# A change to a kernel

A Trainium2 kernel in raw Bass. Each change is traced through the code before it is run; then its result is given, and at the end why.

## The inputs

From the reference program:

~~~python
kernel_name = 'mk_flamingo_gated_d4_seqx_r8_309f21'
~~~

The reference program's inputs, by name, type and shape:

~~~text
x: float32 [2, 512, 128]
ctx_1024: float32 [2, 77, 128]
mask_Bx1xSxS2_if1: int32 [2, 1, 512, 77]
g_xattn: float32 [4]
g_ffn: float32 [4]
L0_xattn_w_sim: float32 [384]
L0_xattn_b_sim: float32 [1]
L0_xattn_W_qv: float32 [512, 128]
L0_xattn_b_qv: float32 [128]
L0_ffn_w1_shared: float32 [128, 512]
L0_ffn_w2_shared: float32 [512, 128]
L0_ffn_w1_routed: float32 [8, 128, 512]
L0_ffn_w2_routed: float32 [8, 512, 128]
L0_ffn_w_router: float32 [128, 8]
L1_xattn_Wq: float32 [128, 1024]
L1_xattn_Wk: float32 [128, 1024]
L1_xattn_Wv: float32 [128, 1024]
L1_xattn_Wo: float32 [1024, 128]
L1_ffn_w1: float32 [512, 128]
L1_ffn_b1: float32 [512]
L1_ffn_w2: float32 [128, 512]
L1_ffn_b2: float32 [128]
L2_xattn_Wq: float32 [128, 128]
L2_xattn_Wk: float32 [128, 128]
L2_xattn_Wv: float32 [128, 128]
L2_xattn_Wo: float32 [128, 128]
L2_xattn_bo: float32 [128]
L2_ffn_w_gate: float32 [512, 128]
L2_ffn_w_up: float32 [512, 128]
L2_ffn_w_down: float32 [128, 512]
L3_xattn_Wq: float32 [128, 128]
L3_xattn_bq: float32 [128]
L3_xattn_Wk: float32 [128, 128]
L3_xattn_bk: float32 [128]
L3_xattn_Wv: float32 [128, 128]
L3_xattn_bv: float32 [128]
L3_ffn_Wr: float32 [128, 8]
L3_ffn_br: float32 [8]
L3_ffn_W1: float32 [8, 128, 512]
L3_ffn_b1: float32 [8, 512]
L3_ffn_W2: float32 [8, 512, 128]
L3_ffn_b2: float32 [8, 128]
~~~

## The kernel

This version passes the check below. Parts that the changes do not touch are left out, as marked.

~~~python
from contextlib import ExitStack
import numpy as np
import concourse.bass as bass
from concourse import mybir
ALU = mybir.AluOpType
ACT = mybir.ActivationFunctionType
F32 = mybir.dt.float32
BF16 = mybir.dt.bfloat16
F32R = mybir.dt.float32r
I32 = mybir.dt.int32
U32 = mybir.dt.uint32
AX = mybir.AxisListType.X
P = 128
B, SEQ, D = 2, 512, 128
TB = SEQ // P
T = B * TB
R = 77
E = 8
FF = 512
C = FF // P
H = 16
HR = H * R
CH = -(-HR // P)
# ... lines 24 to 38 left out
MAGIC = 1.5 * 2.0 ** 23
MASKED = -(2.0 ** 100)
QP = 127.0
LAYERS = ["L0x", "L0f", "L1x", "L1f", "L2x", "L2f", "L3x", "L3f"]
class Ring:
    def __init__(self, banks, full, free, keys):
        self.banks, self.full_sems, self.free_sems = banks, full, free
        self.use = {k: (i % len(banks), i // len(banks)) for i, k in enumerate(keys)}
        assert len(self.use) == len(keys)
    def bank(self, key):
        return self.banks[self.use[key][0]]
    def full(self, key):
        return self.full_sems[self.use[key][0]]
    def free(self, key):
        return self.free_sems[self.use[key][0]]
# ... lines 54 to 57 left out
    def filled(self, key):
        return self.full(key), self.use[key][1] + 1
    def freed(self, key):
        return self.free(key), self.use[key][1] + 1
def bank_keys():
# ... lines 63 to 90 left out
    for layer in ("L1x", "L2x"):
        t += [("lnT", layer, b) for b in range(B)]
# ... lines 93 to 109 left out
    s += [(w, n) for n in range(T) for w in ("gate", "up")]
    t += [("guT", n) for n in range(T)]
    o += [("L2f", b) for b in range(B)]
    t += [("lnT", "L3x", b) for b in range(B)]
    s += [("s3", b) for b in range(B)]
# ... lines 115 to 121 stand in the diff
def program(nc, a, out):
    ctx = ExitStack()
    with ctx:
        def sb(name, shape, dt=F32):
            return ctx.enter_context(nc.sbuf_tensor(name, shape, dt))
        def sem(name):
            return ctx.enter_context(nc.semaphore(name))
# ... lines 129 to 139 left out
        experts = sb("experts", [P, E + 1, 2, FF])
# ... lines 141 to 143 left out
        fw1 = sb("fw1", [P, FF])
# ... lines 145 to 148 left out
        fw_gu = sb("fw_gu", [P, 2, FF])
# ... lines 150 to 155 left out
        ident = sb("ident", [P, P])
        identb = sb("identb", [P, P], BF16)
        ones = sb("ones", [P, P])
        iota8 = sb("iota8", [P, E])
        iotaj = sb("iotaj", [P, NB])
        before = sb("before", [P, P], BF16)
# ... lines 162 to 167 stand in the diff
        cb0 = sb("cb0_row", [1, B * R])
        m1 = sb("m1", [P, B, HR])
        n1 = sb("n1", [P, B, CH, D])
# ... lines 171 to 178 left out
        fw1q = sb("fw1q", [P, FF], BF16)
        fw2q = sb("fw2q", [P, C, D], BF16)
        guq = sb("guq", [P, 2, FF], BF16)
# ... lines 182 to 190 left out
        lnT = sb("lnT", [P, T, P])
        lnTf = lnT[:, :, :].rearrange("p t n -> p (t n)")
        att_all = sb("att_all", [P, B * TB * (R + P)])
        att = att_all[:, 0:B * TB * R].rearrange("p (b t r) -> p b t r", b=B, t=TB)
# ... lines 195 to 200 left out
        wb0 = sb("wb0", [P, B, D])
# ... lines 202 to 216 left out
        hT = sb("hT", [P, 2, C, TB * P])
# ... lines 218 to 221 left out
        xqT = sb("xqT", [P, T * P], BF16)
        hmax = sb("hmax", [P, B * C + 2])
        hall = sb("hall", [1, 2])
# ... lines 225 to 231 stand in the diff
        top3i = sb("top3i", [1, B, 8], U32)
        b1s = sb("b1s", [P, B, C])
        pr = sb("pr", [P, 3, HR])
        prT = sb("prT", [P, 2, CH, P])
# ... lines 236 to 246 stand in the diff
        o2T = hqT
        w1s = prodT
        w2s = acc[:, :, :, :].rearrange("p b t d -> p b (t d)")
        ctxTf = ctxT[:, :, :].rearrange("p b r -> p (b r)")
        ex_flat = experts[:, :, :, :].rearrange("p e w n -> p (e w n)")
        b1_flat = b1_3[:, :, :].rearrange("p e c -> p (e c)")
        xs = pr[:, :, :].rearrange("p n c -> p (n c)")[:, 0:NB * W].rearrange("p (j d) -> p j d", j=NB)
        back = xs.bitcast(U32)
        prTf = prT[:, :, :, :].rearrange("p n c k -> p (n c k)")
        xgT = prTf[:, 0:2 * 4 * P].rearrange("p (g n) -> p g n", g=2)
        hb = prTf[:, 2 * 4 * P:2 * 4 * P + 3 * C * P].rearrange("p (n c k) -> p n c k", n=3, c=C)
        gy = ex_flat[:, 0:K2 * T * D].rearrange("p (k t d) -> p k t d", k=K2, t=T)
        ysb = acc[:, 0, :, :]
        lnk = prTf[:, 0:T * W].rearrange("p (t d) -> p t d", t=T)
        lnk1 = prTf[:, T * W:2 * T * W].rearrange("p (t d) -> p t d", t=T)
        past = acc[:, 1, 0:2, :].rearrange("p a d -> p (a d)")[:, 0:NB * E].rearrange("p (j e) -> p j e", j=NB)
        nT = pr[:, 1:1 + B, :]
# ... lines 264 to 270 stand in the diff
        s_keys, t_keys, o_keys = bank_keys()
        def ring(name, part, keys):
            return Ring(part, [sem(f"{name}{i}_full") for i in range(len(part))],
                        [sem(f"{name}{i}_free") for i in range(len(part))], keys)
        S = ring("S", banks[0:4], s_keys)
        TR = ring("T", banks[4:6], t_keys)
        O = ring("O", banks[6:8], o_keys)
        xg = nc.dram_tensor("xg", (NB * P, W), F32, kind="Internal").ap()
        yt = nc.dram_tensor("yt", (K2 * T * P + NB * P, D), F32, kind="Internal").ap()
        DMAS = {"x0": 1, "x1": 1, "ctx": 3, "gates": 2, "l0x": 4, "wk1": 1, "l1x": 3, "l2x": 2, "l3x": 3, "mask": 1,
                "l1f": 4, "l2f": 2, "l3f": 6, "shared": 2}
        ld_sem = {n: sem("loaded_" + n) for n in DMAS}
        def loaded(name):
            return ld_sem[name], 16 * DMAS[name]
# ... lines 285 to 309 left out
        att_ready = sem("att_ready")
# ... lines 311 to 319 left out
        amax_ready = sem("amax_ready")
        s1_ready = sem("s1_ready")
        hq_ready = sem("hq_ready")
# ... lines 323 to 331 stand in the diff
        def ln_done(layer, b):
            return ln_ready, 2 * LAYERS.index(layer) + b + 1
        def var_done(layer, b):
            return var_ready, 2 * LAYERS.index(layer) + b + 1
        def lnT_done(layer, b):
            return TR.freed(("lnT", layer, b))
# ... lines 338 to 344 left out
        def _(sp):
            def ld(name, dst, src):
                sp.dma_start(dst, src).then_inc(ld_sem[name], 16)
            xr = a["x"].rearrange("b (t p) d -> p (b t) d", p=P)
            ld("x0", x[:, 0:TB, :], xr[:, 0:TB, :])
            ld("x1", x[:, TB:T, :], xr[:, TB:T, :])
            ld("l0x", wqv0[:, :, :], a["wqv0"])
            ld("wk1", wkv1[:, 0, :], a["wk1"])
            ld("mask", mask[:, :, :], a["mask"].rearrange("b (t p) r -> p (b t) r", p=P))
            ld("l0x", bqv0[:, :], a["bqv0"].partition_broadcast(P))
            ld("l0x", w_router[:, :], a["w_router"])
            ld("l1x", wkv1[:, 1, :], a["wv1"])
            ld("l1x", wqT1[:, :, :], a["wqT1"])
            ld("l1x", wo1[:, :, :], a["wo1"])
            ld("l2x", w2x[:, :, :], a["w2x"])
            ld("l2x", bo2[:, :], a["bo2"].partition_broadcast(P))
# ... lines 361 to 371 left out
            sp.wait_ge(zero_ready, 1)
# ... lines 373 to 377 left out
            def weights(j):
                if j >= NW:
                    sp.wait_ge(*O.filled(("dn", j - NW)))
                e = sp.value_load(eid[0:1, j:j + 1], min_val=0, max_val=E - 1)
                sp.dma_start(experts[:, j % NW, :, :].rearrange("p w n -> p (w n)"),
                             a["w12_0"][bass.ds(e * P, P), :]).then_inc(w_loaded[j % NW], 16)
            sp.wait_ge(eid_ready, 1)
            for j in range(1 + T // 2):
                if j > 0:
                    sp.wait_ge(scattered[j - 1], 16 * 2 * K2)
                weights(j)
            sp.wait_ge(*TR.filled(("n1", B - 1, len(TCH) - 1)))
            for g, (j0, j1) in enumerate(GRP):
                sp.dma_start(xs[:, j0:j1, :],
# ... lines 392 to 394 left out
            sp.wait_ge(*O.filled(("dn", NB - 1)))
            for i in range(4):
                sp.wait_ge(y_stored[i], 16 * len(range(i, NB, 4)))
            for b in range(B):
                for k in range(K2):
                    r = k * T * P + b * SEQ
                    sp.dma_start(gy[:, k, b * TB:b * TB + TB, :],
                                 yt[r:r + SEQ, :].rearrange("(t p) d -> p t d", p=P)).then_inc(y_back[b], 16)
            sp.wait_ge(*ln_done("L1x", B - 1))
# ... lines 404 to 415 stand in the diff
            pool.dma_start(gates[:, 4:8], a["g_ffn"].partition_broadcast(P)).then_inc(ld_sem["gates"], 16)
            pool.memset(minus_half[:, :], -0.5).then_inc(pool_step, 1)
            pool.memset(ident[:, :], 0.0).then_inc(pool_step, 1)
# ... lines 419 to 424 stand in the diff
                pool.iota(rows[:, :, D:W].bitcast(I32), pattern=[[P, T], [0, W - D]], base=k * T * P,
                          channel_multiplier=1)
            pool.wait_ge(pool_step, 3)
            pool.affine_select(out=ident[:, :], in_=ident[:, :], compare_op=ALU.not_equal, fill=1.0,
# ... lines 429 to 435 left out
            pool.tensor_copy(identb[:, :], ident[:, :]).then_inc(const_ready, 1)
# ... lines 437 to 448 left out
            pool.wait_ge(att_ready, B)
# ... lines 450 to 453 left out
            def add_bias(layer, bias, gate):
# ... lines 455 to 459 left out
                for b in range(B):
                    rows = x[:, b * TB:b * TB + TB, :]
                    pool.wait_ge(*ln_done(layer, b))
                    pool.tensor_tensor(rows, rows, bias[:, :].unsqueeze(1).to_broadcast([P, TB, D]),
                                       ALU.add).then_inc(biased, 1)
            def normalise(layer):
                for n in range(T):
                    pool.wait_ge(p_recip, T * (layer == "L2x") + n + 1)
                    v = pr4[n % 4].rearrange("p (h r) -> p h r", h=H)
                    pool.tensor_tensor(v, v, psums[:, n % 4, 1, :].unsqueeze(2).to_broadcast([P, H, R]),
                                       ALU.mult).then_inc(p_ready, 1)
            pool.wait_ge(*loaded("l0x"))
# ... lines 472 to 476 left out
            for t in range(T):
                for k, rows in enumerate((lnk, lnk1)):
                    pool.indirect_dma_start(out=xg, out_offset=bass.IndirectOffsetOnAxis(ap=pos[:, k, t:t + 1], axis=0),
                                            in_=rows[:, t, :], in_offset=None).then_inc(scattered[t // 2], 16)
# ... lines 481 to 489 left out
            pool.wait_ge(*loaded("l2x"))
# ... lines 491 to 496 left out
        def _(act):
            def copy_out(ring_, key, dst, src):
                act.wait_ge(*ring_.filled(key))
                act.activation(dst, src, ACT.Copy).then_inc(ring_.free(key), 1)
            def copy_chunks(key, dst, c0, c1):
                bank = TR.bank(key)
                act.wait_ge(*TR.filled(key))
# ... lines 504 to 509 left out
                ins.then_inc(TR.free(key), 1)
# ... lines 511 to 518 left out
            act.wait_ge(*loaded("gates"))
            act.activation(G[:, :], gates[:, :], ACT.Tanh).then_inc(gates_ready, 1)
# ... lines 521 to 531 left out
            for b in range(B):
                act.wait_ge(*S.freed(("sim", b)))
                act.activation(att[:, b, :, :], att[:, b, :, :], ACT.Exp).then_inc(att_exp, 1)
# ... lines 535 to 567 left out
            act.wait_ge(*loaded("l3x"))
            act.wait_ge(*S.filled("k3"))
            act.activation(k3T[:, :], S.bank("k3")[:, 0:B * R], ACT.Identity, bias=b3x[:, 1:2]).then_inc(S.free("k3"), 1)
            for b in range(B):
                for i, (c0, c1) in enumerate(TCH):
                    copy_chunks(("n1", b, i), n1[:, b, :, :], c0, c1)
                if b == 0:
                    act.wait_ge(*S.filled("m3"))
                    act.activation(cb3[:, :], S.bank("m3")[0:1, B * R:2 * B * R], ACT.Copy)
                    act.activation(m3[:, :], S.bank("m3")[:, 0:B * R], ACT.Copy).then_inc(S.free("m3"), 1)
                    copy_out(S, "v3", v3[:, :, :], S.bank("v3")[0:R, 0:B * D].rearrange("r (b d) -> r b d", b=B))
            def shared(b):
                for c in range(C):
                    key = ("sh", b, c)
                    act.wait_ge(*S.filled(key))
                    act.activation(hT[:, b, c, :], S.bank(key)[:, :], ACT.Silu).then_inc(S.free(key), 1)
# ... lines 584 to 593 left out
            for j in range(NB):
# ... lines 595 to 600 left out
                act.activation(hb[:, j % 3, :, :], S.bank(key)[:, :].rearrange("p (c k) -> p c k", c=C),
                               ACT.Silu).then_inc(S.free(key), 1)
# ... lines 603 to 635 left out
            for b in range(B):
                for c in range(C):
                    key = ("h1", b, c)
                    act.wait_ge(*S.filled(key))
                    act.activation(hT[:, b, c, :], S.bank(key)[:, :], ACT.Gelu, bias=wsc[:, 4 + c:5 + c],
                                   scale=wsc[:, 2:3]).then_inc(S.free(key), 1)
# ... lines 642 to 644 left out
            for n in range(T + 2):
                if n < T:
                    act.wait_ge(tscale_ready, n // TB + 1)
                    if n >= 2:
                        act.wait_ge(*S.freed(("up", n - 2)))
                    act.wait_ge(*S.filled(("gate", n)))
                    act.activation(silu[:, n % 2, :], S.bank(("gate", n))[:, :], ACT.Silu,
                                   scale=tsc[:, 2, n:n + 1]).then_inc(S.free(("gate", n)), 1)
                if n == T - 1:
                    load_table(6, ACT.Exp)
                if n == 1:
                    quantised("L2f", 1)
# ... lines 657 to 668 stand in the diff
                act.wait_ge(*S.freed(("s3", b)))
# ... lines 670 to 687 stand in the diff
                if ring_.reused(key):
                    pe.wait_ge(*ring_.freed_before(key))
                return ring_.bank(key)
            def transpose_rows(layer, b, rows=ln):
                key = ("lnT", layer, b)
                bank = acquire(TR, key)
                pe.wait_ge(*ln_done(layer, b))
                for t in range(TB):
                    ins = pe.transpose(bank[:, t * P:t * P + P], rows[:, b * TB + t, 0:D], ident[:, :])
                ins.then_inc(TR.full(key), 1)
            def columns_up(name, cols):
                bank = acquire(S, ("maxT", name))
                n = cols.shape[1]
                pe.transpose(bank[0:n, 0:P], cols, ident[:, :]).then_inc(S.full(("maxT", name)), 1)
            def spread(name, diagonal):
# ... lines 703 to 705 left out
                return pe.matmul(bank[:, 0:n], ones[0:n, :], diagonal, start=True, stop=True)
            def transpose_quantised(layer, b):
                key = ("xqT", layer, b)
                bank = acquire(TR, key)[:, :].bitcast(BF16)
                pe.wait_ge(xq_ready, B * (layer == "L2f") + b + 1)
                for t in range(TB):
                    ins = pe.transpose(bank[:, t * P:t * P + P], xqb[:, b * TB + t, :], identb[:, :])
                ins.then_inc(TR.full(key), 1)
            def transpose_chunks(key, src, c0, c1, id_):
# ... lines 715 to 718 left out
                ins.then_inc(TR.full(key), 1)
            pe.wait_ge(*loaded("ctx"))
# ... lines 721 to 730 left out
            def idle_work(bank, n):
                for _ in range(n):
                    pe.matmul(bank[:, :].rearrange("p (c k) -> p c k", c=C), identb[:, :],
                              onesb[:, :].unsqueeze(1).to_broadcast([P, C, P]), start=True, stop=True)
            def scores_0(b):
                bank = S.bank(("sim", b))
                pe.wait_ge(*lnT_done("L0x", b))
# ... lines 738 to 767 left out
            def probabilities(b):
                bank = acquire(TR, ("aT0", b))
                pe.wait_ge(att_ready, b + 1)
                for t in range(TB):
                    ins = pe.transpose(bank[0:R, t * P:t * P + P], att[:, b, t, :], ident[:, :])
                ins.then_inc(TR.full(("aT0", b)), 1)
# ... lines 774 to 776 left out
            pe.wait_ge(*loaded("l0x"))
# ... lines 778 to 783 left out
            for b in range(B):
                bank = acquire(S, ("hq", b))
                pe.wait_ge(*TR.freed(("aT0", b)))
# ... lines 787 to 819 left out
            def router(b):
                bank = acquire(S, ("router", b))
                pe.wait_ge(*lnT_done("L0f", b))
# ... lines 823 to 825 left out
            pe.wait_ge(*loaded("wk1"))
            keys_values_1(0)
            pe.wait_ge(*loaded("l1x"))
# ... lines 829 to 852 left out
            pe.wait_ge(*loaded("l2x"))
# ... lines 854 to 856 left out
            pe.wait_ge(*loaded("l3x"))
# ... lines 858 to 878 left out
            def group(g):
# ... lines 880 to 883 left out
                ins.then_inc(TR.full(("xgT", g)), 1)
            def block_up(j):
                bank = acquire(S, ("bu", j))
                pe.wait_ge(*TR.freed(("xgT", j // 4)))
# ... lines 888 to 899 left out
            pe.wait_ge(*loaded("shared"))
# ... lines 901 to 918 left out
            def attention(layer):
# ... lines 920 to 933 left out
                def weighted(n):
# ... lines 935 to 937 left out
                    pe.wait_ge(*TR.freed(("pT", layer, n, len(TCH) - 1)))
# ... lines 939 to 959 left out
                def queries(b):
                    bank = acquire(S, ("q2", b))
                    pe.wait_ge(*lnT_done("L2x", b))
# ... lines 963 to 969 left out
                else:
                    pe.wait_ge(*lnT_done("L1x", 0))
# ... lines 972 to 976 left out
                else:
                    pe.wait_ge(*lnT_done("L1x", 1))
# ... lines 979 to 1005 left out
            for b in range(B):
                pe.wait_ge(*TR.freed(("xqT", "L1f", b)))
                for c in range(C):
                    bank = acquire(S, ("h1", b, c))
                    pe.matmul(bank[:, :], fw1q[:, c * P:c * P + P], xqT[:, b * SEQ:b * SEQ + SEQ],
# ... lines 1011 to 1023 left out
            for n in range(T + 3):
                if n == 2:
                    transpose_quantised("L2f", 1)
                if n < T:
                    if n % TB == 0:
                        pe.wait_ge(*TR.freed(("xqT", "L2f", n // TB)))
                    for w, name in enumerate(("gate", "up")):
                        bank = acquire(S, (name, n))
                        pe.matmul(bank[:, :], xqT[:, n * P:n * P + P], guq[:, w, :],
# ... lines 1033 to 1042 stand in the diff
                    key = ("L2f", m // TB)
                    bank = acquire(O, key) if m % TB == 0 else O.bank(key)
                    pe.wait_ge(*TR.freed(("guT", m)))
                    for c in range(C):
                        ins = pe.matmul(bank[:, m % TB * D:(m % TB + 1) * D], guT[:, m, c, :], dq[:, c, :],
# ... lines 1048 to 1050 left out
            def key_bias(b):
                bank = acquire(S, ("s3", b))
                pe.matmul(bank[:, 0:TB * R].rearrange("p (t r) -> p t r", t=TB), ones[0:1, :],
                          cb3[:, b * R:b * R + R].unsqueeze(1).to_broadcast([1, TB, R]), start=True, stop=False)
            def scores_3(b):
                bank = S.bank(("s3", b))
                pe.wait_ge(*lnT_done("L3x", b))
                for t in range(TB):
# ... lines 1059 to 1106 stand in the diff
            def step(ins):
                steps[0] += 1
                ins.then_inc(dve_step, 1)
                dve.wait_ge(dve_step, steps[0])
            def statistics(layer, b):
                for t in range(b * TB, b * TB + TB):
                    ins = dve.bn_stats(bn[:, t, :], x[:, t, :])
                step(ins)
                for t in range(b * TB, b * TB + TB):
                    ins = dve.bn_aggr(mv[:, t, :], bn[:, t, :])
                step(ins)
                dve.tensor_scalar(var[:, b, :], mv[:, b * TB:b * TB + TB, 1], EPS, None, ALU.add).then_inc(var_ready, 1)
            def less_mean(layer, b, out=ln):
                dve.wait_ge(rstd_ready, var_done(layer, b)[1])
                for t in range(b * TB, b * TB + TB):
                    ins = dve.tensor_scalar(out[:, t, 0:D], x[:, t, :], mv[:, t, 0:1], rstd[:, t:t + 1],
                                            ALU.subtract, ALU.mult)
                ins.then_inc(ln_ready, 1)
            def normalise(layer, b, out=ln):
                statistics(layer, b)
                less_mean(layer, b, out)
            def update(key, b, gate, src=None):
                rows = x[:, b * TB:b * TB + TB, :]
                dve.wait_ge(*O.filled(key))
                dve.scalar_tensor_tensor(rows, O.bank(key)[:, :].rearrange("p (t d) -> p t d", t=TB),
                                         G[:, gate:gate + 1], rows, ALU.mult, ALU.add).then_inc(O.free(key), 1)
                dve.wait_ge(*O.freed(key))
            def bc(v, n):
                return v.unsqueeze(2).to_broadcast([P, v.shape[1], n])
            dve.wait_ge(*loaded("x0"))
            statistics("L0x", 0)
            dve.wait_ge(*loaded("ctx"))
            dve.tensor_scalar(m0[:, :, :], ctxT[:, :, :], simw[:, 2:3], simw[:, 0:1], ALU.mult, ALU.add).then_inc(m0_ready, 1)
            dve.wait_ge(*S.filled("cb0"))
            dve.tensor_scalar(cb0[:, :], S.bank("cb0")[0:1, 0:B * R], b_sim[:, 0:1], None, ALU.add).then_inc(S.free("cb0"), 1)
            dve.wait_ge(*S.freed("cb0"))
            less_mean("L0x", 0)
            dve.wait_ge(*loaded("x1"))
            statistics("L0x", 1)
            dve.wait_ge(*loaded("mask"))
# ... lines 1147 to 1158 left out
            def softmax_in(bank_key, b):
# ... lines 1160 to 1162 left out
                dve.tensor_tensor(att[:, b, :, :], v, bc(amax[:, b, :], R), ALU.subtract).then_inc(S.free(bank_key), 1)
            def softmax_out(b, count):
# ... lines 1165 to 1167 left out
                dve.tensor_tensor(att[:, b, :, :], att[:, b, :, :], bc(asum[:, b, :], R), ALU.mult).then_inc(att_ready, 1)
            dve.wait_ge(pen_ready, 1)
            for b in range(B):
                softmax_in(("sim", b), b)
                dve.tensor_reduce(bat[:, b, 0:1], amax[:, b, :], AX, ALU.max).then_inc(bmax_ready, 1)
# ... lines 1173 to 1177 left out
            dve.tensor_scalar(bmax[:, 1:1 + B], ident[0:B, 0:B], bmax[:, 0:1], None, ALU.mult).then_inc(S.free(key), 1)
            key = ("all", "bat")
            dve.wait_ge(*S.filled(key))
            dve.tensor_tensor(bat[:, :, 8:12], amax[:, :, :], bc(S.bank(key)[:, 0:B], TB),
                              ALU.subtract).then_inc(S.free(key), 1)
            softmax_out(1, 2)
            dve.wait_ge(*loaded("l0x"))
            for b in range(B):
                key = ("hq", b)
                dve.wait_ge(*S.filled(key))
                dve.tensor_tensor(prodT[:, b, :], S.bank(key)[:, :], lnTf[:, b * SEQ:b * SEQ + SEQ],
                                  ALU.mult).then_inc(S.free(key), 1)
            for b in range(B):
                dve.wait_ge(*S.filled(("hc", b)))
                step(dve.reciprocal(bat[:, b, 3:4], S.bank(("hc", b))[:, 0:1]))
                dve.tensor_scalar(bat[:, b, 4:5], S.bank(("hc", b))[:, 1:2], bat[:, b, 3:4], None,
                                  ALU.mult).then_inc(S.free(("hc", b)), 1)
                dve.wait_ge(*S.freed(("hc", b)))
                dve.scalar_tensor_tensor(wb0[:, b, :], wqv0[:, 3, :], bat[:, b, 4:5], wqv0[:, 0, :], ALU.mult,
                                         ALU.add).then_inc(wb0_ready, 1)
            def weight_stats():
                dve.wait_ge(*loaded("l1f"))
                dve.wait_ge(*loaded("l2f"))
# ... lines 1201 to 1204 left out
            def weight_quantise():
# ... lines 1206 to 1208 left out
                dve.tensor_scalar(wmax[:, 1:3], ident[0:2, 0:2], wmax[:, 0:1], None, ALU.mult).then_inc(S.free(key), 1)
# ... lines 1210 to 1213 left out
                dve.tensor_scalar(wsc[:, 14:17], S.bank(key)[:, 2:5], 1.0 / (D * FF), 1e-5, ALU.mult,
                                  ALU.max).then_inc(S.free(key), 1)
# ... lines 1216 to 1237 left out
            for b in range(B):
                key = ("router", b)
                dve.wait_ge(*S.filled(key))
                dve.tensor_copy(logits[:, b * TB:b * TB + TB, :],
                                S.bank(key)[:, 0:TB * E].rearrange("p (t e) -> p t e", t=TB)).then_inc(S.free(key), 1)
# ... lines 1243 to 1253 left out
            dve.tensor_tensor(taken[:, :, :], oh[:, 0, :, :], oh[:, 1, :, :], ALU.add).then_inc(taken_ready, 1)
            dve.tensor_tensor(tw[:, 0, :], top[:, :, 1], top[:, :, 0], ALU.subtract).then_inc(gap_ready, 1)
# ... lines 1256 to 1263 left out
            ins.then_inc(S.free("rank"), 1)
# ... lines 1265 to 1280 left out
            def add_shared(b):
                key = ("shy", b)
                rows = x[:, b * TB:b * TB + TB, :]
                dve.wait_ge(*O.filled(key))
                dve.scalar_tensor_tensor(rows, O.bank(key)[:, :].rearrange("p (t d) -> p t d", t=TB), G[:, 4:5], rows,
                                         ALU.mult, ALU.add).then_inc(O.free(key), 1)
# ... lines 1287 to 1297 left out
            for j in range(NB):
# ... lines 1299 to 1302 left out
                dve.tensor_copy(ysb[:, j % 4, :], O.bank(key)[:, 0:D]).then_inc(O.free(key), 1)
# ... lines 1304 to 1306 left out
            def attention(layer, finish):
                base = T * (layer == "L2x")
                def less_max(n):
                    if n >= 4:
                        dve.wait_ge(*TR.filled(("pT", layer, n - 4, len(TCH) - 1)))
                    for i, (h0, h1) in enumerate(HEADS):
# ... lines 1313 to 1316 left out
                        dve.tensor_tensor(pr4[n % 4][:, h0 * R:h1 * R].rearrange("p (h r) -> p h r", h=h1 - h0), v,
                                          bc(pmax[:, n % 4, h0:h1], R), ALU.subtract).then_inc(S.free(key), 1)
                less_max(0)
                for n in range(T):
# ... lines 1321 to 1325 left out
                    dve.reciprocal(psums[:, n % 4, 1, :], psums[:, n % 4, 0, :]).then_inc(p_recip, 1)
# ... lines 1327 to 1338 left out
            def total_scale(i, scale):
                key = ("maxT", i)
                dve.wait_ge(*S.filled(key))
                dve.tensor_reduce(hall[:, i:i + 1], S.bank(key)[0:1, 0:P], AX, ALU.max).then_inc(S.free(key), 1)
                key = ("all", i)
                dve.wait_ge(*S.filled(key))
                dve.tensor_scalar(scale, S.bank(key)[:, 0:1], 1e-6, 1.0 / QP, ALU.max, ALU.mult).then_inc(S.free(key), 1)
# ... lines 1346 to 1348 left out
            for b in range(B):
                rows = ln[:, b * TB:b * TB + TB, :]
                q = qtmp[:, b, :, :]
                step(dve.tensor_scalar(q, rows, wsc[:, 8:9], MAGIC, ALU.mult, ALU.add))
                dve.tensor_scalar(xqb[:, b * TB:b * TB + TB, :], q, MAGIC, None, ALU.subtract).then_inc(xq_ready, 1)
            step(dve.tensor_tensor(wsc[:, 2:3], wsc[:, 3:4], wsc[:, 0:1], ALU.mult))
            dve.tensor_scalar(wsc[:, 4:8], fb1[:, :], wsc[:, 2:3], None, ALU.mult).then_inc(s1_ready, 1)
            for b in range(B):
                for c in range(C):
                    dve.wait_ge(*S.freed(("h1", b, c)))
                    ins = dve.tensor_reduce(hmax[:, b * C + c:b * C + c + 1], hT[:, b, c, :], AX, ALU.max,
                                            apply_absolute_value=True)
            step(ins)
            dve.tensor_reduce(hmax[:, B * C + 1:B * C + 2], hmax[:, 0:B * C], AX, ALU.max).then_inc(amax_ready, 1)
            total_scale(1, wsc[:, 9:10])
            step(dve.reciprocal(wsc[:, 10:11], wsc[:, 9:10]))
            for b in range(B):
                v = hT[:, b, :, :]
                step(dve.tensor_scalar(v, v, wsc[:, 10:11], MAGIC, ALU.mult, ALU.add))
                dve.tensor_scalar(hqb[:, :, b * SEQ:b * SEQ + SEQ], v, MAGIC, None, ALU.subtract).then_inc(hq_ready, 1)
            step(dve.tensor_scalar(wsc[:, 11:12], wsc[:, 9:10], wsc[:, 1:2], G[:, 5:6], ALU.mult, ALU.mult))
            for b in range(B):
                key = ("L1f", b)
                q, rows = qtmp[:, b, :, :], x[:, b * TB:b * TB + TB, :]
                dve.wait_ge(*O.filled(key))
                dve.tensor_tensor(q, O.bank(key)[:, :].rearrange("p (t d) -> p t d", t=TB),
                                  b2_1[:, :].unsqueeze(1).to_broadcast([P, TB, D]), ALU.add).then_inc(O.free(key), 1)
                dve.wait_ge(*O.freed(key))
                step(dve.scalar_tensor_tensor(rows, q, wsc[:, 11:12], rows, ALU.mult, ALU.add))
                normalise("L2x", b)
            def finish_l2x(b):
                ts = slice(b * TB, b * TB + TB)
                dve.wait_ge(biased, B + 1 + b + 2)
                update(("o2", b), b, 2)
                normalise("L2f", b)
                dve.wait_ge(*ln_done("L2f", b))
                step(dve.tensor_reduce(tsc[:, 0, ts], ln[:, ts, :], AX, ALU.max, apply_absolute_value=True))
                step(dve.tensor_scalar(tsc[:, 0, ts], tsc[:, 0, ts], 1e-5, 1.0 / QP, ALU.max, ALU.mult))
                step(dve.reciprocal(tsc[:, 1, ts], tsc[:, 0, ts]))
                for t in range(TB):
                    n = b * TB + t
                    ins = dve.tensor_scalar(qtmp[:, b, t, :], ln[:, n, :], tsc[:, 1, n:n + 1], MAGIC, ALU.mult, ALU.add)
                step(ins)
                dve.tensor_scalar(xqb[:, ts, :], qtmp[:, b, :, :], MAGIC, QP, ALU.subtract, ALU.min).then_inc(xq_ready, 1)
                dve.tensor_scalar(tsc[:, 3, ts], tsc[:, 0, ts], wsc[:, 15:16], None, ALU.mult)
                dve.tensor_scalar(tsc[:, 2, ts], tsc[:, 0, ts], wsc[:, 14:15], None, ALU.mult).then_inc(tscale_ready, 1)
            attention("L2x", finish_l2x)
            def down_update(m):
                key = ("L2f", m // TB)
# ... lines 1398 to 1423 stand in the diff
                dve.wait_ge(*O.filled(key))
                for m in range(b * TB, b * TB + TB):
# ... lines 1426 to 1432 stand in the diff
                softmax_out(b, B + b + 1)
            def choose(b):
                key = ("pick", b)
                dve.wait_ge(*S.filled(key))
                dve.scalar_tensor_tensor(sc3[:, b, :], S.bank(key)[0:1, 0:E], 1.0 / SEQ, br3[:, :], ALU.mult,
                                         ALU.add).then_inc(S.free(key), 1)
# ... lines 1439 to 1466 stand in the diff
    f = {k: np.asarray(v) for k, v in i.items()}
    c = f["ctx_1024"]
    w2 = f["L0_ffn_w2_routed"].reshape(8, 4, 128, 128).transpose(0, 2, 1, 3).reshape(8, 128, 512)
    return {
# ... lines 1471 to 1473 left out
        "simw": f["L0_xattn_w_sim"].reshape(3, 128).T, "b_sim": f["L0_xattn_b_sim"].reshape(1, 1),
        "wqv0": rows(f["L0_xattn_W_qv"], 4), "bqv0": f["L0_xattn_b_qv"],
        "w_router": f["L0_ffn_w_router"], "w1_s": f["L0_ffn_w1_shared"],
        "w2_s": f["L0_ffn_w2_shared"].reshape(4, 128, 128).transpose(1, 0, 2).reshape(128, 512),
        "w12_0": np.concatenate([f["L0_ffn_w1_routed"], w2], axis=2).reshape(8 * 128, 1024),
        "wqT1": rows(f["L1_xattn_Wq"].T, 8), "wk1": f["L1_xattn_Wk"], "wv1": f["L1_xattn_Wv"],
        "wo1": rows(f["L1_xattn_Wo"], 8),
        "fw1": f["L1_ffn_w1"].T, "fb1": f["L1_ffn_b1"].reshape(4, 128).T, "fw2": rows(f["L1_ffn_w2"].T, 4),
        "b2_1": f["L1_ffn_b2"],
        "w2x": np.stack([f["L2_xattn_W" + k].T for k in "qkvo"], axis=1), "bo2": f["L2_xattn_bo"],
        "fw_gu": np.stack([f["L2_ffn_w_gate"].T, f["L2_ffn_w_up"].T], axis=1), "fw_d": rows(f["L2_ffn_w_down"].T, 4),
        "w3x": np.stack([f["L3_xattn_Wq"], f["L3_xattn_Wk"].T, f["L3_xattn_Wv"].T], axis=1),
        "b3x": np.stack([f["L3_xattn_bq"], f["L3_xattn_bk"]], axis=1), "bv3": f["L3_xattn_bv"][None],
# ... lines 1487 to 1493 stand in the diff
    from concourse.bass_utils import run_bass_kernel_spmd
    nc = bacc.Bacc("TRN2", target_bir_lowering=False, num_devices=1)
    arrays, args = {}, {}
# ... lines 1497 to 1500 left out
    out = nc.dram_tensor("out_x", (B, SEQ, D), F32, kind="ExternalOutput").ap()
# ... lines 1502 to 1504 left out
~~~

## The check

Each version is built for the chip and then run in the instruction-level simulator with its race detector on. The run must end, and the outputs must be finite and agree with the reference within bounds. A version can fail by a data race, a semaphore race, a deadlock, NaN or inf, wrong values, a read of memory that it has not written, or a refusal by the build. The simulator fills memory that was never written with NaN and refuses most reads of bytes that still belong to an earlier tile.

## Change 1, to the kernel above

~~~diff
--- before.py
+++ after.py
@@ -115,7 +115,7 @@
     t += [("aT3", b) for b in range(B)]
     o += [("L3x", b) for b in range(B)]
     t += [("lnT", "L3f", b) for b in range(B)]
-    s += [("pick", b) for b in range(B)]
+    s += [("pick", 0), ("pick", 1)]
     s += [("h3", b, c) for b in range(B) for c in range(C)]
     o += [("L3f", b) for b in range(B)]
     return s, t, o
@@ -162,6 +162,7 @@
         onesb = sb("onesb", [P, P], BF16)
         headmask = sb("headmask", [P, H])
         magic = sb("magic", [P, 1])
+        less_magic = sb("less_magic", [P, 1])
         G = sb("G", [P, 8])
         minus_half = sb("minus_half", [P, TB])
         m0 = sb("m0", [P, B, R])
@@ -225,7 +226,6 @@
         bmax = sb("bmax", [B, 1 + B])
         spare = sb("spare", [P, 8])
         tsc = sb("tsc", [P, 8, T])
-        gub = sb("gub", [P, 2, FF], BF16)
         sum3 = sb("sum3", [P, B])
         sc3 = sb("sc3", [1, B, 8])
         top3 = sb("top3", [1, B, 8])
@@ -236,11 +236,10 @@
         kv1T = hT[:, :, :, :].rearrange("p n c k -> p (n c k)")[:, 0:2 * NK1 * B * R].rearrange(
             "p (w c r) -> p w c r", w=2, c=NK1)
         silu = pr[:, :, 0:FF]
-        guf = prT[:, :, 0:C, :].rearrange("p n c k -> p n (c k)")
+        guf = pr[:, :, FF:2 * FF]
         hqb = wkv1[:, :, :].rearrange("p w n -> p (w n)").bitcast(BF16).rearrange("p (c n) -> p c n", c=C)
         guT = hqb[:, :, :].rearrange("p c n -> p (c n)").rearrange("p (t c k) -> p t c k", t=T, c=C)
         qtmp = wqT1[:, :, :].rearrange("p (b t) d -> p b t d", b=B)
-        b2s = wb0[0:1, :, :]
         mask = att_all[:, 0:B * TB * R].rearrange("p (n r) -> p n r", r=R).bitcast(I32)
         cw1 = hqT[0:R, 0, 0:B * D].rearrange("r (b d) -> r b d", b=B)
         q2T = hqT
@@ -264,7 +263,7 @@
         pr4 = [pr[:, 0, :], pr[:, 1, :], pr[:, 2, :], att_all[:, 0:HR]]
         v2T = [wkv1[:, :, :].rearrange("p w n -> p (w n)")[:, 0:HR],
                hq_prod[:, :, :, :].rearrange("p w b n -> p (w b n)")[:, 0:HR]]
-        b2_flat = m1[:, :, :].rearrange("p b n -> p (b n)")[0:1, 0:E * D]
+        b2_flat = m1[:, :, :].rearrange("p b n -> p (b n)")[:, 0:E * D]
         def flat(w):
             return w[:, :, :].rearrange("p c k -> p (c k)")
         banks = [ctx.enter_context(nc.psum_tensor(f"bank{i}", [P, 512], F32)) for i in range(8)]
@@ -323,9 +322,9 @@
         tscale_ready = sem("tscale_ready")
         gscale_ready = sem("gscale_ready")
         gq_ready = sem("gq_ready")
-        gub_ready = sem("gub_ready")
         pick_ready = sem("pick_ready")
         pick2_ready = sem("pick2_ready")
+        down_done = sem("down_done")
         biased = sem("biased")
         x_final = sem("x_final")
         stored = sem("stored")
@@ -404,12 +403,12 @@
             ld("l3f", experts[:, 0:E, 0, :], a["w1_3"])
             ld("l3f", experts[:, 0:E, 1, :], a["w2_3"])
             sp.wait_ge(*O.filled(("L1x", B - 1)))
-            ld("l3f", b2_flat, a["b2_3"])
+            ld("l3f", b2_flat, a["b2_3"].partition_broadcast(P))
             outr = out.rearrange("b (t p) d -> p (b t) d", p=P)
-            for b in range(B):
-                sp.wait_ge(x_final, b + 1)
-                sp.dma_start(outr[:, b * TB:b * TB + TB, :], x[:, b * TB:b * TB + TB, :]).then_inc(stored, 16)
-            sp.wait_ge(stored, 16 * B)
+            for i in range(T // 2):
+                sp.wait_ge(x_final, i + 1)
+                sp.dma_start(outr[:, 2 * i:2 * i + 2, :], x[:, 2 * i:2 * i + 2, :]).then_inc(stored, 16)
+            sp.wait_ge(stored, 16 * (T // 2))
         @block.gpsimd
         def _(pool):
             pool.dma_start(gates[:, 0:4], a["g_xattn"].partition_broadcast(P)).then_inc(ld_sem["gates"], 16)
@@ -419,6 +418,7 @@
             pool.memset(headmask[:, :], 1.0).then_inc(pool_step, 1)
             pool.memset(ones[:, :], 1.0)
             pool.memset(magic[:, :], MAGIC)
+            pool.memset(less_magic[:, :], -MAGIC)
             pool.iota(iota8[:, :], pattern=[[1, E]], base=0, channel_multiplier=0,
                       allow_small_or_imprecise_dtypes=True).then_inc(const_ready, 1)
             for k, rows in enumerate((lnk, lnk1)):
@@ -657,12 +657,14 @@
                 if 1 <= n <= T:
                     m = n - 1
                     act.wait_ge(gscale_ready, m + 1)
-                    act.activation(guf[:, m % 2, :], guf[:, m % 2, :], ACT.Identity, bias=magic[:, :],
+                    act.activation(guf[:, m % 3, :], guf[:, m % 3, :], ACT.Identity, bias=magic[:, :],
                                    scale=tsc[:, 5, m:m + 1]).then_inc(gq_ready, 1)
                 if n >= 2:
                     m = n - 2
-                    copy_out(TR, ("guT", m), guT[:, m, :, :],
-                             TR.bank(("guT", m))[:, :].bitcast(BF16)[:, 0:FF].rearrange("p (c k) -> p c k", c=C))
+                    key = ("guT", m)
+                    act.wait_ge(*TR.filled(key))
+                    act.activation(guT[:, m, :, :], TR.bank(key)[:, :].rearrange("p (c k) -> p c k", c=C),
+                                   ACT.Identity, bias=less_magic[:, :]).then_inc(TR.free(key), 1)
             for b in range(B):
                 transposed("L3x", b)
             for b in range(B):
@@ -670,18 +672,25 @@
                 act.activation(att[:, b, :, :], att[:, b, :, :], ACT.Exp, scale=D ** -0.5).then_inc(att_exp, 1)
             for b in range(B):
                 copy_out(TR, ("aT3", b), attT[:, b, :], TR.bank(("aT3", b))[0:R, :])
-            for b in range(B):
+            def summed(b):
                 key = ("lnT", "L3f", b)
                 act.wait_ge(*TR.filled(key))
                 act.activation(lnTf[:, b * SEQ:b * SEQ + SEQ], TR.bank(key)[:, :], ACT.Copy,
                                accum_out=sum3[:, b:b + 1]).then_inc(TR.free(key), 1)
-            for b in range(B):
-                act.wait_ge(pick_ready, b + 1)
-                for c in range(C):
-                    key = ("h3", b, c)
-                    act.wait_ge(*S.filled(key))
-                    act.activation(hT[:, b, c, :], S.bank(key)[:, :], ACT.Relu,
-                                   bias=b1s[:, b, c:c + 1]).then_inc(S.free(key), 1)
+            def relu(b, c):
+                key = ("h3", b, c)
+                act.wait_ge(*S.filled(key))
+                act.activation(hT[:, b, c, :], S.bank(key)[:, :], ACT.Relu,
+                               bias=b1s[:, b, c:c + 1]).then_inc(S.free(key), 1)
+            summed(0)
+            act.wait_ge(pick_ready, 1)
+            relu(0, 0)
+            summed(1)
+            for c in range(1, C):
+                relu(0, c)
+            act.wait_ge(pick_ready, B)
+            for c in range(C):
+                relu(1, c)
         @block.tensor
         def _(pe):
             def acquire(ring_, key):
@@ -1033,10 +1042,10 @@
                                   start=True, stop=True).then_inc(S.full((name, n)), 1)
                 if 2 <= n <= T + 1:
                     m = n - 2
-                    bank = acquire(TR, ("guT", m))[:, :].bitcast(BF16)
-                    pe.wait_ge(gub_ready, m + 1)
+                    bank = acquire(TR, ("guT", m))
+                    pe.wait_ge(gq_ready, m + 1)
                     for c in range(C):
-                        ins = pe.transpose(bank[:, c * P:c * P + P], gub[:, m % 2, c * P:c * P + P], identb[:, :])
+                        ins = pe.transpose(bank[:, c * P:c * P + P], guf[:, m % 3, c * P:c * P + P], ident[:, :])
                     ins.then_inc(TR.full(("guT", m)), 1)
                 if n >= 3:
                     m = n - 3
@@ -1059,48 +1068,69 @@
                     ins = pe.matmul(bank[:, t * R:t * R + R], lnT[:, b * TB + t, :], m3[:, b * R:b * R + R],
                                     start=False, stop=t == TB - 1)
                 ins.then_inc(S.full(("s3", b)), 1)
-            for b in range(B):
-                key_bias(b)
-            for b in range(B):
-                transpose_rows("L3x", b)
-                scores_3(b)
-            for b in range(B):
-                bank = acquire(TR, ("aT3", b))
-                pe.wait_ge(att_ready, B + b + 1)
-                for t in range(TB):
-                    ins = pe.transpose(bank[0:R, t * P:t * P + P], att[:, b, t, :], ident[:, :])
-                ins.then_inc(TR.full(("aT3", b)), 1)
-            for b in range(B):
+            def attention_out_3(b):
                 bank = acquire(O, ("L3x", b))
                 pe.wait_ge(*TR.freed(("aT3", b)))
                 for t in range(TB):
                     ins = pe.matmul(bank[:, t * D:t * D + D], attT[:, b, t * P:t * P + P], v3[:, b, :],
                                     start=True, stop=True)
                 ins.then_inc(O.full(("L3x", b)), 1)
-            pe.wait_ge(*loaded("l3f"))
-            for b in range(B):
-                transpose_rows("L3f", b)
+            def probabilities_3(b):
+                bank = acquire(TR, ("aT3", b))
+                pe.wait_ge(att_ready, B + b + 1)
+                for t in range(TB):
+                    ins = pe.transpose(bank[0:R, t * P:t * P + P], att[:, b, t, :], ident[:, :])
+                ins.then_inc(TR.full(("aT3", b)), 1)
+            for b in range(B):
+                key_bias(b)
+            idle_work(acquire(TR, ("lnT", "L3x", 0)), 6)
+            transpose_rows("L3x", 0)
+            idle_work(acquire(TR, ("lnT", "L3x", 1)), 2)
+            scores_3(0)
+            idle_work(acquire(TR, ("lnT", "L3x", 1)), 6)
+            transpose_rows("L3x", 1)
+            idle_work(acquire(TR, ("aT3", 0)), 2)
+            scores_3(1)
+            idle_work(acquire(TR, ("aT3", 0)), 4)
+            for b in range(B):
+                probabilities_3(b)
+            for b in range(B):
+                attention_out_3(b)
+            def pick(b):
                 bank = acquire(S, ("pick", b))
                 pe.wait_ge(*lnT_done("L3f", b))
                 pe.matmul(bank[0:1, 0:E], sum3[:, b:b + 1], wr3[:, :], start=True, stop=True).then_inc(S.full(("pick", b)), 1)
-            for b in range(B):
+            def up_3(b, c):
+                bank = acquire(S, ("h3", b, c))
                 pe.wait_ge(pick_ready, b + 1)
-                for c in range(C):
-                    bank = acquire(S, ("h3", b, c))
-                    pe.wait_ge(*lnT_done("L3f", b))
-                    pe.matmul(bank[:, :], w1s[:, b, c * P:c * P + P], lnTf[:, b * SEQ:b * SEQ + SEQ],
-                              start=True, stop=True).then_inc(S.full(("h3", b, c)), 1)
-            for b in range(B):
+                pe.wait_ge(*lnT_done("L3f", b))
+                pe.matmul(bank[:, :], w1s[:, b, c * P:c * P + P], lnTf[:, b * SEQ:b * SEQ + SEQ],
+                          start=True, stop=True).then_inc(S.full(("h3", b, c)), 1)
+            def down_3(b):
                 bank = acquire(O, ("L3f", b))
                 pe.wait_ge(pick2_ready, b + 1)
                 pe.wait_ge(*S.freed(("h3", b, C - 1)))
-                pe.matmul(bank[:, :].rearrange("p (t d) -> p t d", t=TB), ones[0:1, :],
-                          b2s[:, b, :].unsqueeze(1).to_broadcast([1, TB, D]), start=True, stop=False)
                 for t in range(TB):
                     for c in range(C):
                         ins = pe.matmul(bank[:, t * D:t * D + D], hT[:, b, c, t * P:t * P + P], w2s[:, b, c * P:c * P + P],
-                                        start=False, stop=t == TB - 1 and c == C - 1)
-                ins.then_inc(O.full(("L3f", b)), 1)
+                                        start=c == 0, stop=c == C - 1)
+                    if t % 2 == 1:
+                        ins.then_inc(down_done, 1)
+            pe.wait_ge(*loaded("l3f"))
+            idle_work(acquire(TR, ("lnT", "L3f", 0)), 12)
+            transpose_rows("L3f", 0)
+            idle_work(acquire(S, ("pick", 0)), 3)
+            pick(0)
+            idle_work(acquire(S, ("pick", 1)), 6)
+            up_3(0, 0)
+            transpose_rows("L3f", 1)
+            pick(1)
+            for c in range(1, C):
+                up_3(0, c)
+            for c in range(C):
+                up_3(1, c)
+            for b in range(B):
+                down_3(b)
         @block.vector
         def _(dve):
             steps = [0]
@@ -1398,26 +1428,18 @@
                 ins = dve.scalar_tensor_tensor(x[:, m, :], O.bank(key)[:, m % TB * D:(m % TB + 1) * D], tsc[:, 6, m:m + 1],
                                                x[:, m, :], ALU.mult, ALU.add)
                 return ins
-            for n in range(T + 1):
-                if n < T:
-                    dve.wait_ge(*S.filled(("up", n)))
-                    dve.wait_ge(*S.freed(("gate", n)))
-                    g = guf[:, n % 2, :]
-                    if n >= 2:
-                        dve.wait_ge(gub_ready, n - 1)
-                    dve.scalar_tensor_tensor(g, S.bank(("up", n))[:, :], tsc[:, 3, n:n + 1], silu[:, n % 2, :],
-                                             ALU.mult, ALU.mult).then_inc(S.free(("up", n)), 1)
-                    dve.wait_ge(*S.freed(("up", n)))
-                    step(dve.tensor_reduce(tsc[:, 4, n:n + 1], g, AX, ALU.max, apply_absolute_value=True))
-                    step(dve.tensor_scalar(tsc[:, 4, n:n + 1], tsc[:, 4, n:n + 1], 1e-5, 1.0 / QP, ALU.max, ALU.mult))
-                    dve.reciprocal(tsc[:, 5, n:n + 1], tsc[:, 4, n:n + 1]).then_inc(gscale_ready, 1)
-                if n >= 1:
-                    m = n - 1
-                    if m >= 2:
-                        dve.wait_ge(*TR.filled(("guT", m - 2)))
-                    dve.wait_ge(gq_ready, m + 1)
-                    dve.tensor_scalar(gub[:, m % 2, :], guf[:, m % 2, :], MAGIC, QP, ALU.subtract,
-                                      ALU.min).then_inc(gub_ready, 1)
+            for n in range(T):
+                dve.wait_ge(*S.filled(("up", n)))
+                dve.wait_ge(*S.freed(("gate", n)))
+                if n >= 3:
+                    dve.wait_ge(*TR.filled(("guT", n - 3)))
+                g = guf[:, n % 3, :]
+                dve.scalar_tensor_tensor(g, S.bank(("up", n))[:, :], tsc[:, 3, n:n + 1], silu[:, n % 2, :],
+                                         ALU.mult, ALU.mult).then_inc(S.free(("up", n)), 1)
+                dve.wait_ge(*S.freed(("up", n)))
+                step(dve.tensor_reduce(tsc[:, 4, n:n + 1], g, AX, ALU.max, apply_absolute_value=True))
+                step(dve.tensor_scalar(tsc[:, 4, n:n + 1], tsc[:, 4, n:n + 1], 1e-5, 1.0 / QP, ALU.max, ALU.mult))
+                dve.reciprocal(tsc[:, 5, n:n + 1], tsc[:, 4, n:n + 1]).then_inc(gscale_ready, 1)
             step(dve.tensor_scalar(tsc[:, 6, :], tsc[:, 4, :], wsc[:, 16:17], G[:, 6:7], ALU.mult, ALU.mult))
             for b in range(B):
                 key = ("L2f", b)
@@ -1426,7 +1448,10 @@
                     ins = down_update(m)
                 ins.then_inc(O.free(key), 1)
                 dve.wait_ge(*O.freed(key))
-                normalise("L3x", b)
+                if b == 0:
+                    statistics("L3x", 0)
+            less_mean("L3x", 0)
+            normalise("L3x", 1)
             for b in range(B):
                 softmax_in(("s3", b), b)
             for b in range(B):
@@ -1439,28 +1464,36 @@
                 dve.wait_ge(*S.freed(key))
                 step(dve.max(top3[:, b, :], sc3[:, b, :]))
                 step(dve.max_index(top3i[:, b, :], top3[:, b, :], sc3[:, b, :]))
-            def copy_chosen(b):
+            def chosen_up(b):
                 e = dve.value_load(top3i[0:1, b, 0:1], min_val=0, max_val=E - 1)
                 dve.tensor_copy(w1s[:, b, :], ex_flat[:, bass.ds(e * (2 * FF), FF)])
                 dve.tensor_copy(b1s[:, b, :], b1_flat[:, bass.ds(e * C, C)]).then_inc(pick_ready, 1)
-                dve.tensor_copy(w2s[:, b, :], ex_flat[:, bass.ds(e * (2 * FF) + FF, FF)])
-                dve.tensor_copy(b2s[:, b, :], b2_flat[:, bass.ds(e * D, D)]).then_inc(pick2_ready, 1)
-            for b in range(B):
-                update(("L3x", b), b, 3)
-                statistics("L3f", b)
-                if b == 0:
-                    less_mean("L3f", b)
+                return e
+            def chosen_down(b, e):
+                rows = x[:, b * TB:b * TB + TB, :]
+                dve.tensor_copy(w2s[:, b, :], ex_flat[:, bass.ds(e * (2 * FF) + FF, FF)]).then_inc(pick2_ready, 1)
+                step(dve.scalar_tensor_tensor(rows, b2_flat[:, bass.ds(e * D, D)].unsqueeze(1).to_broadcast([P, TB, D]),
+                                              G[:, 7:8], rows, ALU.mult, ALU.add))
+            update(("L3x", 0), 0, 3)
+            statistics("L3f", 0)
+            update(("L3x", 1), 1, 3)
+            less_mean("L3f", 0)
+            statistics("L3f", 1)
             dve.wait_ge(*loaded("l3f"))
             choose(0)
+            e0 = chosen_up(0)
             less_mean("L3f", 1)
-            copy_chosen(0)
+            chosen_down(0, e0)
             choose(1)
-            copy_chosen(1)
-            for b in range(B):
-                rows, key = x[:, b * TB:b * TB + TB, :], ("L3f", b)
-                dve.wait_ge(*O.filled(key))
-                dve.scalar_tensor_tensor(rows, O.bank(key)[:, :].rearrange("p (t d) -> p t d", t=TB), G[:, 7:8],
-                                         rows, ALU.mult, ALU.add).then_inc(x_final, 1)
+            e1 = chosen_up(1)
+            chosen_down(1, e1)
+            for b in range(B):
+                for i in range(2):
+                    ts = slice(b * TB + 2 * i, b * TB + 2 * i + 2)
+                    dve.wait_ge(down_done, 2 * b + i + 1)
+                    dve.scalar_tensor_tensor(x[:, ts, :],
+                                             O.bank(("L3f", b))[:, 2 * i * D:2 * i * D + 2 * D].rearrange("p (t d) -> p t d", t=2),
+                                             G[:, 7:8], x[:, ts, :], ALU.mult, ALU.add).then_inc(x_final, 1)
 def layout(i):
     def rows(w, n):
         return w.reshape(n, 128, -1).transpose(1, 0, 2)
@@ -1487,7 +1520,7 @@
         "wr3": f["L3_ffn_Wr"], "br3": f["L3_ffn_br"][None], "w1_3": f["L3_ffn_W1"].transpose(1, 0, 2),
         "b1_3": f["L3_ffn_b1"].reshape(8, 4, 128).transpose(2, 0, 1),
         "w2_3": f["L3_ffn_W2"].reshape(8, 4, 128, 128).transpose(2, 0, 1, 3).reshape(128, 8, 512),
-        "b2_3": f["L3_ffn_b2"].reshape(1, -1),
+        "b2_3": f["L3_ffn_b2"].reshape(-1),
     }
 def kernel(**inputs):
     import concourse.bacc as bacc
~~~

### Trace

1. Hunks in order.
- S keys: `("pick", 0), ("pick", 1)` spelled out, the same list.
- New `less_magic` [P,1]; `gub`, `b2s` and `gub_ready` removed; `down_done` added.
- `guf` moves from `prT` to `pr[:, :, FF:2*FF]`, three slots.
- `b2_flat` covers all partitions of `m1`, loaded by `partition_broadcast(P)`; host `b2_3` is 1-D.
- SP stores four halves on `x_final` 1..4.
- Pool memsets `less_magic`.
- ACT: `guf[:, m % 3]`; guT evacuated as fp32 with bias `less_magic`; `summed` and `relu` interleaved.
- PE: fp32 transposes of `guf` on `gq_ready`; `idle_work` inserted; `pick`, `up_3`, `down_3` reordered; `down_3` increments `down_done` instead of `O.full`.
- DVE: gub stage gone; L3x and L3f statistics reordered; bias added in `chosen_down`; final update per half bank.

2. Shape of `guf`. HR = 16·77 = 1232 and columns 512..1024 fit; `silu` holds 0..512, so they are disjoint. Slot 2 is written by DVE at n = 2 before ACT or PE reads it. Earlier users of `pr` (`pr4`) finish before DVE passes `finish_l2x`, which waits on the o2 bank. The transpose is fp32 with `ident` into 4·128 = 512 fp32 columns, exactly one bank.

3. Reuse of guf slots. n = 0, 1, 2 write slots 0, 1, 2. At n = 3, slot 0 was last read by the transposes of m = 0; `dve.wait_ge(*TR.filled(("guT", n - 3)))` covers them, and those waited on `gq_ready` ≥ 1, which covers ACT's in-place write. At n = 7, slot 1 waits for guT 4. Is there a cycle? PE at trip n transposes m = n−2 after `gq_ready` ≥ n−1, given by ACT in trip n−1 after `gscale_ready` from DVE trip n−2, which needs guT n−5, issued in PE trip n−3. Every link points backwards.

4. Values of guT. ACT forms g·scale + MAGIC, the transpose carries it, and ACT adds −MAGIC. The dropped `min QP` clamp: scale is 127/max(|g|, 1e-5), so the rounded value is at most 127, exact in bf16. `less_magic` is written on Pool beside `magic`, before the iota that increments `const_ready`; ACT's wait on that is left out.

5. `b2_flat` now overwrites all partitions of `m1`, 1024 of 2464 columns. The load follows `sp.wait_ge(*O.filled(("L1x", B - 1)))`, as before; the L1x score matmuls that read `m1` are left out. The count `"l3f": 6` is unchanged, and DVE waits `loaded("l3f")` before `chosen_down`.

6. `idle_work` banks. Each call goes through `acquire`, which waits for the previous user's free. Repeated `acquire` of one key repeats a wait already met. With T keys alternating between two banks: lnT L3x 0, L3x 1, aT3 0, aT3 1. `acquire(("aT3", 0))` needs lnT L3x 0 freed, which `scores_3(0)` already required. The s3 banks hold open groups from `key_bias`, but idle work goes to T banks, so their written-bits stay. For S: s3 0, s3 1, pick 0, pick 1, then h3 0..7 take bank offsets 0,1,2,3,0,1,2,3,0,1,2,3. `idle_work` on pick 1's bank precedes `pick(1)`, which has `start=True`; no reader is active there.

7. Reordered tail, checked for a cycle. `up_3(0,0)` takes offset 0 (s3 0, freed) and needs `pick_ready` 1: DVE `choose(0)` needs pick 0, issued earlier. `transpose_rows("L3f", 1)` needs `less_mean("L3f", 1)`, which follows `chosen_up(0)` and needs `rstd_ready` from printed-out-of-range lines after `statistics("L3f", 1)`. ACT runs `summed(0)`, `relu(0,0)`, `summed(1)`; `pick(1)` follows. h3(0,3) shares pick 1's bank and needs `choose(1)`, which needs only pick 1. h3(1,0) shares h3(0,0)'s bank, freed by `relu(0,0)`. The chain resolves. In L3x, `var_ready` and `ln_ready` still count batch 0 then batch 1.

8. `chosen_down(b)` writes `x` rows of batch b, which `less_mean("L3f", b)` read on DVE. For b = 0, `choose(0)` holds `step` waits in between; for b = 1, `choose(1)` does. Its own `step` orders it before the final update. Sum: x + G7·b2 + G7·down, the same as before.

9. `down_3` against the final update. For b = 0, PE issues t = 0, 1 into columns 0..256 of `O.bank(("L3f", 0))`, and the last matmul of t = 1 brings `down_done` to 1. Directly after, with no wait, PE issues t = 2, 3: eight matmuls into columns 256..512 of the same bank, all 128 partitions. DVE does `dve.wait_ge(down_done, 2 * b + i + 1)` with b = 0, i = 0, so 1, and reads columns 0..256 of that bank. Does anything keep this read from the writes of t = 2, 3? PE has no wait on `x_final` or `O.free` inside the loop, and DVE's read does not wait for value 2. The Trainium skill, "PSUM — Partial Sum Buffer", states that a TensorE write and a VectorE read in one bank and quadrant collide even on disjoint columns, with wrong data and an error status, and that guards must be by bank. The old `dve.wait_ge(*O.filled(key))` covered the whole bank and is gone. The same holds for b = 1: value 3 releases a read while t = 2, 3 are written. For i = 1 (values 2, 4) the bank is complete. The two accesses are unordered on every schedule.

10. Accumulation in `down_3`: `start=c == 0` per t clears the bank's bits, but each group closes before the next opens, so finished data stays. `down_done` is incremented by PE matmuls only, in order, 1..4.

11. Stores. `x_final` 1..4 map to tiles 0-1, 2-3, 4-5, 6-7, matching `2*i`; `stored` ends at 64.

12. Weighing. Steps 2 to 8 close on printed waits, apart from lines left out. Step 9 is a PSUM bank conflict that no semaphore orders: DVE reads the first half of the L3f bank while PE writes the second half. It is forecast to be met first, as a data race.

Verdict before the run: it fails with a data race (chance of passing: 17 in 100).

### Result

The version failed with a data race.

~~~text
PsumBankConflict: PSUM bank conflict (core 0): DVE READ(bank7) and the earlier PE WRITE(bank7) both use PSUM bank 7, partitions 0-31, and nothing orders them: the earlier instruction is PE instruction #1159 and engine DVE is only synchronized with PE instructions through #1151.
Prior Instruction I-2952 :  PE Matmult out=[dt.float32@bank7_set+384:[[512, 128], [1, 128]]] in=[dt.float32@acc_set+384:[[1024, 128], [1, 128]], dt.float32@hT_set+1920:[[4096, 128], [1, 128]]] start_tensor_calc=False stop_tensor_calc=True tile_size=(128, 128) tile_position=(0, 0)  update:S[down_done]++1
Current Instruction I-4077 : DVE TensorScalarPtr wait:S[down_done]>=1 out=[dt.float32@x_set:[[1024, 128], [1, 256]]] in=[dt.float32@bank7_set:[[512, 128], [1, 256]], dt.float32@G_set+7:[[8, 128], [1, 1]], dt.float32@x_set:[[1024, 128], [1, 256]]] op0=AluOpType.mult reverse0=False op1=AluOpType.add reverse1=False apply_transpose=False is_tensor_scalar_addr=False is_scalar_tensor_tensor=True is_tensor_tensor_scan=False negate_second_output=False  update:S[x_final]++1
~~~

## Trying a fix

Step 9 found this fault. I-4077 is DVE's first-half read of bank7 at `down_done` 1, synchronized through PE #1151; I-2952, PE #1159, is the last matmul of t = 3, at column 384. The wait must cover both halves, for b = 1 as well.

~~~diff
--- before.py
+++ after.py
@@ -1491,5 +1491,5 @@
                 for i in range(2):
                     ts = slice(b * TB + 2 * i, b * TB + 2 * i + 2)
-                    dve.wait_ge(down_done, 2 * b + i + 1)
+                    dve.wait_ge(down_done, 2 * b + 2)
                     dve.scalar_tensor_tensor(x[:, ts, :],
                                              O.bank(("L3f", b))[:, 2 * i * D:2 * i * D + 2 * D].rearrange("p (t d) -> p t d", t=2),
~~~

DVE now waits for 2, then 4, so every matmul into the bank precedes either half's read; batch 1 writes the other O bank meanwhile. PE brings the count to 4 without waiting on these reads, so no cycle arises. The half updates and four stores on `x_final` stay. The remaining risk is a wrong value or a fault after this point that the stop hid; the printed arithmetic and counts agree, so passing is likely. Chance of passing: 90 in 100.

The patched version passed the check.

The run confirms the wait: both half updates now start after the bank's last matmul, at counts 2 and 4. The patch cures the fault for both batches, in the simulator; it was not run on a chip. It gives up the overlap of the first half's update with the second half's matmuls, but keeps the half stores. Giving each half its own bank in `down_3` could keep that overlap.

## Why change 1 failed

The deciding rule comes from the Trainium skill, "PSUM — Partial Sum Buffer": a TensorE write and a VectorE read in one bank and quadrant collide even on disjoint columns, giving an error status and wrong data. A chip would be harmed too when they overlap (not run). Before the change DVE waited on `O.filled(key)`, which the last matmul into the bank raised, so the whole bank was covered.

The trace in hindsight. Step 9 decided it, and its second case, b = 1 at value 3, has the same form and is closed by the same line of the patched version, which waits for 4 there. Step 10 holds too: the count comes from PE matmuls in order, so 2 and 4 mark full banks. Steps 4, 5 and 7 rested on left-out lines: ACT's wait covering `less_magic`, the L1x readers of `m1`, and the producer of `rstd_ready`. The patch touches none of them and the version passes, which eases these doubts for the simulator only.

To carry over. When a change releases a PSUM reader early, after part of a matmul sequence, check whether the remaining matmuls write the same bank and quadrant. Disjoint columns give no protection. Either the remaining matmuls write another bank or other quadrants than the read uses, or a semaphore orders the two: the reader waits for the last write into that bank and quadrant, or the remaining matmuls wait for the read.
